# A change to a kernel

A Trainium2 kernel in Tile for eight cores. Each change is traced through the code before it is run; then its result is given, and at the end why.

## The reference

~~~python
import numpy as np
import jax
import jax.numpy as jnp
def _softmax(x, axis=-1):
    return jax.nn.softmax(x, axis=axis)
def _gelu(x):
    return jax.nn.gelu(x, approximate=True)
def _silu(x):
    return jax.nn.silu(x)
def _sigmoid(x):
    return jax.nn.sigmoid(x)
def _layernorm(x, axis=-1, eps=1e-05):
    m = jnp.mean(x, axis=axis, keepdims=True)
    v = jnp.var(x, axis=axis, keepdims=True)
    return (x - m) / jnp.sqrt(v + eps)
def _scatter_add(tgt, idx, src, axis=0):
    return tgt.at[idx].add(src)
def _segment_sum(src, seg, n):
    return jax.ops.segment_sum(src, seg, n)
kernel_name = 'mk_xattn_ffn_d1_seqx_r8_7d802f'
def setup_float32(seed: int=0):
    np.random.seed(seed)
    _w = jnp.asarray
    def _rec_inputs():
        import jax
        import jax.numpy as jnp
        _rk = jax.random.key(0)
        x = 7.22e-05 + 1 * jax.random.normal(jax.random.fold_in(_rk, 1), (8, 56, 128), jnp.float32)
        _lenS = 56 - jax.random.randint(jax.random.fold_in(_rk, 7), (8,), 0, max(1, 56 // 4) + 1, jnp.int32)
        _lenS2 = 1500 - jax.random.randint(jax.random.fold_in(_rk, 8), (8,), 0, max(1, 1500 // 4) + 1, jnp.int32)
        _ctx_768P = jax.random.normal(jax.random.fold_in(_rk, 11), (8, 16, 96), jnp.float32)
        _ctx_768c = jax.random.dirichlet(jax.random.fold_in(_rk, 511), 0.3 * jnp.ones((16,), jnp.float32), (8, 1500))
        _ctx_768t = jnp.einsum('bsk,bkd->bsd', _ctx_768c, _ctx_768P)
        _ctx_768t = _ctx_768t * jax.lax.rsqrt(jnp.mean(jnp.square(_ctx_768t)) + 1e-12) * 0.953939
        ctx_768 = 2.09791e-05 + 1.00001 * (_ctx_768t + 0.3 * jax.random.normal(jax.random.fold_in(_rk, 611), (8, 1500, 96), jnp.float32))
        return (x, ctx_768)
    x, ctx_768 = _rec_inputs()
    def _L0_xattn_setup():
        import jax, jax.numpy as jnp
        import numpy as np
        HEADS = 8
        DIM_HEAD = 64
        SCALE = DIM_HEAD ** (-0.5)
        key = jax.random.key(0)
        ks = jax.random.split(key, 7)
        b, n, m = (4, 256, 128)
        qd, cd, inner = (128, 96, HEADS * DIM_HEAD)
        s = lambda fan_in: 1.0 / np.sqrt(fan_in)
        return {'x': jax.random.normal(ks[0], (b, n, qd), jnp.float32), 'context': jax.random.normal(ks[1], (b, m, cd), jnp.float32), 'Wq': jax.random.normal(ks[2], (qd, inner), jnp.float32) * s(qd), 'Wk': jax.random.normal(ks[3], (cd, inner), jnp.float32) * s(cd), 'Wv': jax.random.normal(ks[4], (cd, inner), jnp.float32) * s(cd), 'Wout': jax.random.normal(ks[5], (inner, qd), jnp.float32) * s(inner), 'bout': jax.random.normal(ks[6], (qd,), jnp.float32) * 0.01}
    _L0_xattn_all = _L0_xattn_setup()
    _L0_xattn_in = {k: v for k, v in _L0_xattn_all.items() if k in ('Wq', 'Wk', 'Wv', 'Wout', 'bout')}
    del _L0_xattn_all
    def _L0_ffn_setup():
        import jax, jax.numpy as jnp
        import numpy as np
        QMAX = 127.0
        def _ste_round(v):
            return v + jax.lax.stop_gradient(jnp.round(v) - v)
        def _act_fake_quant(x, clip_factor):
            scale = jax.nn.sigmoid(clip_factor) * jnp.max(jnp.abs(x)) / QMAX
            return jnp.clip(_ste_round(x / scale), -QMAX - 1.0, QMAX) * scale
        def _weight_fake_quant(w):
            scale = jnp.max(jnp.abs(w), axis=1, keepdims=True) / QMAX
            return jnp.clip(_ste_round(w / scale), -QMAX - 1.0, QMAX) * scale
        key = jax.random.key(0)
        k1, k2, k3, k4 = jax.random.split(key, 4)
        B, S, H, I = (8, 1024, 128, 352)
        return {'x': jax.random.normal(k1, (B, S, H), dtype=jnp.float32), 'clip_x': jnp.full((1,), 4.0, dtype=jnp.float32), 'clip_down': jnp.full((1,), 4.0, dtype=jnp.float32), 'w_gate': jax.random.normal(k2, (I, H), dtype=jnp.float32) * 0.02, 'w_up': jax.random.normal(k3, (I, H), dtype=jnp.float32) * 0.02, 'w_down': jax.random.normal(k4, (H, I), dtype=jnp.float32) * 0.02}
    _L0_ffn_all = _L0_ffn_setup()
    _L0_ffn_in = {k: v for k, v in _L0_ffn_all.items() if k in ('clip_x', 'clip_down', 'w_gate', 'w_up', 'w_down')}
    del _L0_ffn_all
    return {'x': x, 'ctx_768': ctx_768, 'L0_xattn_Wq': _L0_xattn_in['Wq'], 'L0_xattn_Wk': _L0_xattn_in['Wk'], 'L0_xattn_Wv': _L0_xattn_in['Wv'], 'L0_xattn_Wout': _L0_xattn_in['Wout'], 'L0_xattn_bout': _L0_xattn_in['bout'], 'L0_ffn_clip_x': _L0_ffn_in['clip_x'], 'L0_ffn_clip_down': _L0_ffn_in['clip_down'], 'L0_ffn_w_gate': _L0_ffn_in['w_gate'], 'L0_ffn_w_up': _L0_ffn_in['w_up'], 'L0_ffn_w_down': _L0_ffn_in['w_down']}
def reference_float32(x, ctx_768, L0_xattn_Wq, L0_xattn_Wk, L0_xattn_Wv, L0_xattn_Wout, L0_xattn_bout, L0_ffn_clip_x, L0_ffn_clip_down, L0_ffn_w_gate, L0_ffn_w_up, L0_ffn_w_down):
    import jax
    import jax.numpy as jnp
    def _L0_xattn_ref(x, context, Wq, Wk, Wv, Wout, bout):
        import jax, jax.numpy as jnp
        import numpy as np
        HEADS = 8
        DIM_HEAD = 64
        SCALE = DIM_HEAD ** (-0.5)
        b, n, _ = x.shape
        m = context.shape[1]
        q = (x @ Wq).reshape(b, n, HEADS, DIM_HEAD)
        k = (context @ Wk).reshape(b, m, HEADS, DIM_HEAD)
        v = (context @ Wv).reshape(b, m, HEADS, DIM_HEAD)
        sim = jnp.einsum('bihd,bjhd->bhij', q, k) * SCALE
        attn = jax.nn.softmax(sim, axis=-1)
        out = jnp.einsum('bhij,bjhd->bihd', attn, v).reshape(b, n, HEADS * DIM_HEAD)
        return out @ Wout + bout
    def _L0_ffn_ref(x, clip_x, clip_down, w_gate, w_up, w_down):
        import jax, jax.numpy as jnp
        import numpy as np
        QMAX = 127.0
        def _ste_round(v):
            return v + jax.lax.stop_gradient(jnp.round(v) - v)
        def _act_fake_quant(x, clip_factor):
            scale = jax.nn.sigmoid(clip_factor) * jnp.max(jnp.abs(x)) / QMAX
            return jnp.clip(_ste_round(x / scale), -QMAX - 1.0, QMAX) * scale
        def _weight_fake_quant(w):
            scale = jnp.max(jnp.abs(w), axis=1, keepdims=True) / QMAX
            return jnp.clip(_ste_round(w / scale), -QMAX - 1.0, QMAX) * scale
        xq = _act_fake_quant(x, clip_x[0])
        gate = jnp.einsum('bsh,ih->bsi', xq, _weight_fake_quant(w_gate))
        up = jnp.einsum('bsh,ih->bsi', xq, _weight_fake_quant(w_up))
        h = _act_fake_quant(jax.nn.silu(gate) * up, clip_down[0])
        return jnp.einsum('bsi,hi->bsh', h, _weight_fake_quant(w_down))
    x = x + _L0_xattn_ref(_layernorm(x, axis=-1), ctx_768, L0_xattn_Wq, L0_xattn_Wk, L0_xattn_Wv, L0_xattn_Wout, L0_xattn_bout)
    x = x + _L0_ffn_ref(_layernorm(x, axis=-1), L0_ffn_clip_x, L0_ffn_clip_down, L0_ffn_w_gate, L0_ffn_w_up, L0_ffn_w_down)
    return x
_drawn_inputs = setup_float32
def setup_float32(seed=0):
    import zlib
    import numpy as np
    out = dict(_drawn_inputs(seed))
    spreads = {}
    factors = {'L0_xattn_bout': 5.997,
     'L0_ffn_w_gate': 5.712,
     'L0_ffn_w_up': 5.062,
     'L0_ffn_w_down': 5.111}
    for name, (base, spread) in spreads.items():
        noise = np.random.default_rng([zlib.crc32(name.encode()), seed]).standard_normal(out[name].shape)
        drawn = base * np.exp(spread * noise) if base else spread * noise
        out[name] = jnp.asarray(drawn.astype(out[name].dtype))
    for name, factor in factors.items():
        out[name] = (out[name] * factor).astype(out[name].dtype)
    return out
def setup_inputs():
    return {k: jnp.asarray(v).astype(jnp.bfloat16) for k, v in setup_float32(0).items()}
def reference(**inputs):
    out = reference_float32(**{k: v.astype(jnp.float32) for k, v in inputs.items()})
    return jax.tree.map(lambda v: v.astype(jnp.bfloat16), out)
~~~

## The kernel

This version passes the check below.

~~~python
import struct
from concourse import bass, mybir
from concourse.libnrt import PhysicalAddress, get_dma_mask_from_physical, logical_to_physical_core_id
F32 = mybir.dt.float32
BF = mybir.dt.bfloat16
FH = mybir.dt.float16
I32 = mybir.dt.int32
ALU = mybir.AluOpType
ACT = mybir.ActivationFunctionType
AX = mybir.AxisListType
ENG = mybir.EngineType
PSUM = bass.MemoryType.PSUM
N = 56
D = 128
CD = 96
H = 8
KP = 125
NJ = 12
EPS = 1e-5
HALF = 1536.0
HK = 700
ONES2 = struct.unpack("f", struct.pack("I", 0x3F803F80))[0]
SHIFT = 24.0
ZLO = 1.0
ZHI = 60000.0
CORES = 8
def input_shard_spec():
    batch = (("core_a", "core_b", "hbm"), None, None)
    return {"x": batch, "ctx_768": batch}
def kernel(tc, ins, outs):
    nc = tc.nc
    sb_cm = tc.tile_pool(name="sb", bufs=1)
    wk_cm = tc.tile_pool(name="wk", bufs=2)
    sim_cm = tc.tile_pool(name="ps_sim", bufs=2, space=PSUM)
    acc_cm = tc.tile_pool(name="ps_acc", bufs=2, space=PSUM)
    tp_cm = tc.tile_pool(name="ps_tp", bufs=2, space=PSUM)
    with sb_cm as sb, wk_cm as wk, sim_cm as ps_sim, acc_cm as ps_acc, tp_cm as ps_tp:
        kernel(nc, tc, ins, outs[0], sb, wk, ps_sim, ps_acc, ps_tp)
def kernel(nc, tc, ins, out, sb, wk, ps_sim, ps_acc, ps_tp):
    pe, act, dve, pool = nc.tensor, nc.scalar, nc.vector, nc.gpsimd
    def T(shape, dt, name):
        return sb.tile(shape, dt, name=name, tag=name)
    def PT(shape, dt, name):
        return ps_tp.tile(shape, dt, name=name, tag="tp")
    def PS(shape, dt, name):
        return ps_sim.tile(shape, dt, name=name, tag="sp")
    def PA(shape, dt, name):
        return ps_acc.tile(shape, dt, name=name, tag="acc")
    M1 = T([128, CORES, 1], F32, "M1")
    M2 = T([128, CORES, 1], F32, "M2")
    oall = T([N, 7, D], BF, "oall")
    warm = T([128, 128], BF, "warm")
    dve.memset(warm[:].bitcast(F32), 0.0)
    dve.memset(oall[:].rearrange("n b d -> n (b d)").bitcast(F32), 0.0)
    identf = T([128, 128], F32, "identf")
    pool.memset(identf[:], 1.0)
    pool.affine_select(out=identf[:], in_=identf[:], pattern=[[-1, 128]], compare_op=ALU.is_equal,
                       fill=0.0, base=0, channel_multiplier=1)
    x_sb = T([N, D], BF, "x_sb")
    wq = T([D, 512], BF, "wq")
    wkk = T([CD, 512], BF, "wkk")
    ctx = T([KP, NJ, CD], BF, "ctx")
    wv = T([CD, 512], BF, "wv")
    wo = T([128, 4, D], BF, "wo")
    w2 = T([128, 6, D], BF, "w2")
    wd = T([D, 352], BF, "wd")
    bb = T([N, D], BF, "bb")
    clips = T([128, 2], BF, "clips")
    with tc.collective(replica_groups=[list(range(CORES))], shared_outs=[M1[:], M2[:], oall[:]], sems=3) as cc, \
            tc.manual_schedule(engines={ENG.PE, ENG.Activation, ENG.DVE, ENG.Pool, ENG.SP}):
        nc.sync.dma_start(out=x_sb[:], in_=ins["x"][0])
        ctx_src = ins["ctx_768"][0].rearrange("(p j) d -> p j d", j=NJ)
        act.dma_start(out=wkk[:], in_=ins["L0_xattn_Wk"][:, :])
        nc.sync.dma_start(out=wq[:], in_=ins["L0_xattn_Wq"][:, :])
        nc.sync.dma_start(out=ctx[:, 0:4, :], in_=ctx_src[:, 0:4, :])
        nc.sync.dma_start(out=ctx[:, 4:12, :], in_=ctx_src[:, 4:12, :])
        nc.sync.dma_start(out=wv[:], in_=ins["L0_xattn_Wv"][:, :])
        nc.sync.dma_start(out=wo[:], in_=ins["L0_xattn_Wout"].rearrange("(c p) d -> p c d", p=128))
        for k, nm in enumerate(("L0_ffn_w_gate", "L0_ffn_w_up")):
            src = ins[nm]
            nc.sync.dma_start(out=w2[:, 3 * k:3 * k + 2, :], in_=src[0:256, :].rearrange("(c p) d -> p c d", p=128))
            nc.sync.dma_start(out=w2[:, 3 * k + 2, :], in_=src[224:352, :])
        nc.sync.dma_start(out=wd[:], in_=ins["L0_ffn_w_down"][:, :])
        act.preload_act_table_set("natural_log_exp_and_others")
        epsc = T([N, 1], F32, "epsc")
        dve.memset(epsc[:], EPS)
        ident = T([128, 128], BF, "ident")
        dve.tensor_copy(ident[:], identf[:])
        identh = T([128, 128], FH, "identh")
        dve.tensor_copy(identh[:], identf[:])
        ctxT = T([CD + 1, NJ * KP], BF, "ctxT")
        dve.memset(ctxT[CD:CD + 1, 0:HK].bitcast(F32), ONES2)
        qk = T([CD + 1, 8, N], FH, "qk")
        ones112 = T([112, 1], F32, "ones112")
        ctx1 = T([KP, NJ, 98], BF, "ctx1")
        pool.memset(qk[CD:CD + 1, :, :].rearrange("p h n -> p (h n)"), -SHIFT)
        pool.memset(ones112[:], 1.0)
        pool.memset(ctx1[:, :, CD:98], 1.0)
        pool.dma_start(out=bb[:], in_=ins["L0_xattn_bout"][:].partition_broadcast(N))
        pool.dma_start(out=clips[:, 0:1], in_=ins["L0_ffn_clip_x"][:].partition_broadcast(128))
        pool.dma_start(out=clips[:, 1:2], in_=ins["L0_ffn_clip_down"][:].partition_broadcast(128))
        wps = PA([128, 128], F32, "wps")
        def heat(n):
            for k in range(n):
                pe.matmul(wps[:], lhsT=warm[:], rhs=warm[:], start=True, stop=True)
        heat(23)
        st = T([N, 6], F32, "st")
        dve.bn_stats(out=st[:], in_=x_sb[:])
        mv = T([N, 2], F32, "mv")
        dve.bn_aggr(out=mv[:], in_=st[:])
        dve.memset(ctxT[CD:CD + 1, HK:].bitcast(F32), ONES2)
        lv = T([N, 1], F32, "lv")
        act.activation(out=lv[:], in_=mv[:, 1:2], func=ACT.Ln, bias=epsc[:])
        rs = T([N, 1], F32, "rs")
        act.activation(out=rs[:], in_=lv[:], func=ACT.Exp, scale=-0.5)
        xn = T([N, D], FH, "xn")
        dve.tensor_scalar(out=xn[:], in0=x_sb[:], scalar1=mv[:, 0:1], scalar2=rs[:], op0=ALU.subtract, op1=ALU.mult)
        pwk = PT([128, 4, CD], BF, "pwk")
        for c in range(4):
            pe.transpose(pwk[:, c, :], wkk[:, 128 * c:128 * c + 128], ident[0:CD, 0:CD])
        wkT = T([128, 4, CD], BF, "wkT")
        act.copy(wkT[:], pwk[:])
        heat(5)
        def ctx_group(g, pool_of):
            pc = pool_of([CD, 4, 128], BF, "pc%d" % g)
            for k in range(4):
                pe.transpose(pc[:, k, 0:KP], ctx[:, 4 * g + k, :], ident[0:KP, 0:KP])
            return pc
        def ctx_out(copy, g, pc):
            copy(ctxT[0:CD, 500 * g:500 * g + 500].rearrange("p (j n) -> p j n", j=4), pc[:, :, 0:KP])
        pxn = PT([D, N], FH, "pxn")
        pe.transpose(pxn[:], xn[:], identh[0:N, 0:N])
        xnT = T([D, N], FH, "xnT")
        dve.tensor_copy(xnT[:], pxn[:])
        pc0 = ctx_group(0, PS)
        pool.tensor_copy(ctx1[:, 0:4, 0:CD], ctx[:, 0:4, :])
        pool.tensor_copy(ctx1[:, 4:12, 0:CD], ctx[:, 4:12, :])
        qT = T([128, 4, N], FH, "qT")
        pq = [PT([128, 2, N], F32, "pq%d" % k) for k in range(2)]
        for c in range(4):
            pe.matmul(pq[c // 2][:, c % 2, :], lhsT=wq[:, 128 * c:128 * c + 128], rhs=xnT[:], start=True, stop=True)
        for s in range(2):
            rows = slice(64 * s, 64 * s + 64)
            dve.tensor_copy(qT[rows, 0:2], pq[0][rows])
            act.copy(qT[rows, 2:4], pq[1][rows])
        ctx_out(act.copy, 0, pc0)
        def fold_k(s, pool_of):
            pqk = [pool_of([CD, 2, N], F32, "pqk%d" % k) for k in range(2)]
            for c in range(4):
                pe.matmul(pqk[c // 2][:, c % 2, :], lhsT=wkT[64 * s:64 * s + 64, c, :], rhs=qT[64 * s:64 * s + 64, c, :],
                          start=True, stop=True)
            dve.tensor_copy(qk[0:CD, 4 * s:4 * s + 2, :], pqk[0][:])
            dve.tensor_copy(qk[0:CD, 4 * s + 2:4 * s + 4, :], pqk[1][:])
        fold_k(0, PA)
        pc1 = ctx_group(1, PS)
        pwv = PT([128, 4, CD], BF, "pwv")
        for c in range(4):
            pe.transpose(pwv[:, c, :], wv[:, 128 * c:128 * c + 128], ident[0:CD, 0:CD])
        wvT = T([128, 4, CD], BF, "wvT")
        dve.tensor_copy(wvT[:], pwv[:])
        pc2 = ctx_group(2, PT)
        ctx_out(act.copy, 1, pc1)
        ctx_out(dve.tensor_copy, 2, pc2)
        def sims(hf, g):
            sp = PS([KP, 2, 512], F32, "sp")
            for k in range(4):
                j = 4 * g + k
                pe.matmul(sp[:, k // 2, 224 * (k % 2):224 * (k % 2) + 224], lhsT=ctxT[:, KP * j:KP * j + KP],
                          rhs=qk[:, 4 * hf:4 * hf + 4, :].rearrange("p c n -> p (c n)"), start=True, stop=True)
            pr = wk.tile([KP, 2, 448], FH, name="pr", tag="pr", bufs=3)
            if (hf, g) in ((0, 0), (1, 2)):
                for b in range(2):
                    act.activation(out=pr[:, b, :], in_=sp[:, b, 0:448], func=ACT.Exp, scale=0.125)
            else:
                act.activation(out=pr[:], in_=sp[:, :, 0:448], func=ACT.Exp, scale=0.125)
            return pr
        def pv(acc, pr, g):
            for k in range(4):
                j = 4 * g + k
                for c in range(2):
                    lo = 224 * (k % 2) + 112 * c
                    pe.matmul(acc[:, c, :], lhsT=pr[:, k // 2, lo:lo + 112], rhs=ctx1[:, j, 0:97],
                              start=(j == 0 and c == 0), stop=(j == NJ - 1), skip_group_check=True)
        on = T([112, 4, CD], FH, "on")
        ot = T([CD, 4, 112], FH, "ot")
        rz = T([112, 4], F32, "rz")
        zc = T([112, 4], F32, "zc")
        bad = T([112, 4], F32, "bad")
        def scale_rows(acc, hf):
            sl = slice(2 * hf, 2 * hf + 2)
            dve.reciprocal(rz[:, sl], acc[:, :, CD])
            dve.tensor_tensor(out=on[:, sl, :], in0=acc[:, :, 0:CD],
                              in1=rz[:, sl].unsqueeze(2).to_broadcast([112, 2, CD]), op=ALU.mult)
        def check_rows(acc, hf):
            sl = slice(2 * hf, 2 * hf + 2)
            dve.tensor_scalar(out=zc[:, sl], in0=acc[:, :, CD], scalar1=ZHI, scalar2=None, op0=ALU.min)
            dve.scalar_tensor_tensor(out=bad[:, sl], in0=zc[:, sl], scalar=ZLO, in1=acc[:, :, CD],
                                     op0=ALU.max, op1=ALU.not_equal)
        def flip(hf):
            pot = PT([CD, 2, 112], FH, "pot")
            for c in range(2):
                pe.transpose(pot[:, c, :], on[:, 2 * hf + c, :], identh[0:112, 0:112])
            return pot
        def flip_out(hf, pot):
            dve.tensor_copy(ot[:, 2 * hf:2 * hf + 2, :], pot[:])
        wvo = T([CD, 8, D + 2], FH, "wvo")
        wom = T([128, 4, 2], FH, "wom")
        pool.memset(wom[:].rearrange("p c s -> p (c s)"), 0.0)
        def mean_o():
            src, n = wo, D
            while n > 1:
                n //= 2
                t = T([128, 4, n], F32, "wos%d" % n)
                pool.tensor_tensor(out=t[:], in0=src[:, :, 0:n], in1=src[:, :, n:2 * n], op=ALU.add)
                src = t
            for s in range(2):
                rows = slice(64 * s, 64 * s + 64)
                pool.tensor_scalar(out=wom[rows, :, s], in0=src[rows, :, 0], scalar1=-1.0 / D, scalar2=None, op0=ALU.mult)
        def fold_o(s):
            pw = PT([CD, 4, D], F32, "pw")
            for c in range(4):
                pe.matmul(pw[:, c, :], lhsT=wvT[64 * s:64 * s + 64, c, :], rhs=wo[64 * s:64 * s + 64, c, :],
                          start=True, stop=True)
            return pw
        def keep_o(s, pw):
            dve.tensor_copy(wvo[:, 4 * s:4 * s + 4, 0:D], pw[:])
        def fold_mean():
            pm = PA([CD, 4, 2], F32, "pom")
            for c in range(4):
                pe.matmul(pm[:, c, :], lhsT=wvT[:, c, :], rhs=wom[:, c, :], start=True, stop=True)
            return pm
        def keep_mean(pm):
            dve.tensor_copy(wvo[:, :, D].rearrange("p (s c) -> p c s", s=2), pm[:])
        def project(py, hf):
            for h in range(4 * hf, 4 * hf + 4):
                c, s = divmod(h, 2)
                pe.matmul(py[:], lhsT=ot[:, c, N * s:N * s + N], rhs=wvo[:, h, 0:D + 1], start=(h == 0), stop=(h == H - 1))
        xb = T([N, D], F32, "xb")
        xbs = T([N, 1], F32, "xbs")
        xbm = T([N, 1], F32, "xbm")
        x1 = T([N, D], F32, "x1")
        nm = T([N, 1], F32, "nm")
        xc = T([N, D], F32, "xc")
        sq = T([N, D], F32, "sq")
        ss = T([N, 1], F32, "ss")
        lv2 = T([N, 1], F32, "lv2")
        rs2 = T([N, 1], F32, "rs2")
        rm0 = T([N, 1], F32, "rm0")
        rm1 = T([N, 1], F32, "rm1")
        def residual_ln(py):
            dve.tensor_tensor(out=nm[:], in0=py[:, D:D + 1], in1=xbm[:], op=ALU.add)
            dve.tensor_tensor(out=x1[:], in0=py[:, 0:D], in1=xb[:], op=ALU.add)
            act.activation(out=sq[:], in_=x1[:], func=ACT.Square, bias=nm[:], accum_out=ss[:])
            dve.tensor_scalar(out=xc[:], in0=x1[:], scalar1=nm[:], scalar2=None, op0=ALU.add)
            act.activation(out=lv2[:], in_=ss[:], func=ACT.Ln, bias=epsc[:], scale=1.0 / D)
            act.activation(out=rs2[:], in_=lv2[:], func=ACT.Exp, scale=-0.5)
            dve.tensor_reduce(out=rm0[:], in_=xc[:], axis=AX.X, op=ALU.max, apply_absolute_value=True)
        def rowmax():
            dve.tensor_tensor(out=rm1[:], in0=rm0[:], in1=rs2[:], op=ALU.mult)
        amax = T([128, 6], F32, "amax")
        wsc = T([128, 6], F32, "wsc")
        winv = T([128, 6], F32, "winv")
        w2q = T([128, 6, D], FH, "w2q")
        w2T = T([D, 6, 128], FH, "w2T")
        chalf = T([128, N], FH, "chalf")
        pool.memset(chalf[:], -HALF)
        nhalf = T([128, 1], F32, "nhalf")
        pool.memset(nhalf[:], -HALF)
        def gu_max():
            dve.tensor_reduce(out=amax[:], in_=w2[:], axis=AX.X, op=ALU.max, apply_absolute_value=True)
        def gu_scale():
            dve.tensor_scalar(out=wsc[:], in0=amax[:], scalar1=1.0 / 127.0, scalar2=None, op0=ALU.mult)
            dve.reciprocal(winv[:], wsc[:])
        def gu_quant(c):
            pool.tensor_scalar(out=w2q[:, c, :], in0=w2[:, c, :], scalar1=winv[:, c:c + 1], scalar2=HALF,
                              op0=ALU.mult, op1=ALU.add)
        dmax = T([D, 1], F32, "dmax")
        dsc = T([D, 1], F32, "dsc")
        dinv = T([D, 1], F32, "dinv")
        dt_ = T([D, 352], FH, "dt_")
        wdq = T([D, 352], FH, "wdq")
        wdT = T([128, 3, D], FH, "wdT")
        ce = T([128, 2], F32, "ce")
        ce1 = T([128, 2], F32, "ce1")
        sg = T([128, 2], F32, "sg")
        idsc = T([128, 2, 128], F32, "idsc")
        def d_max():
            dve.tensor_reduce(out=dmax[:], in_=wd[:], axis=AX.X, op=ALU.max, apply_absolute_value=True)
        def d_scale():
            dve.tensor_scalar(out=dsc[:], in0=dmax[:], scalar1=1.0 / 127.0, scalar2=None, op0=ALU.mult)
            dve.reciprocal(dinv[:], dsc[:])
        def d_quant():
            pool.tensor_scalar(out=dt_[:], in0=wd[:], scalar1=dinv[:], scalar2=HALF, op0=ALU.mult, op1=ALU.add)
            pool.tensor_scalar(out=wdq[:], in0=dt_[:], scalar1=HALF, scalar2=dsc[:], op0=ALU.subtract, op1=ALU.mult)
        pool.tensor_tensor(out=xb[:], in0=x_sb[:], in1=bb[:], op=ALU.add)
        mean_o()
        acc0 = PA([112, 2, 97], F32, "acc0")
        p0 = sims(0, 0)
        p1 = sims(0, 1)
        fold_k(1, PT)
        pw = fold_o(0)
        keep_o(0, pw)
        gu_max()
        p2 = sims(0, 2)
        act.activation(out=ce[:], in_=clips[:], func=ACT.Exp, scale=-1.0)
        pool.tensor_scalar(out=ce1[:], in0=ce[:], scalar1=1.0, scalar2=127.0, op0=ALU.add, op1=ALU.mult)
        pv(acc0, p0, 0)
        p3 = sims(1, 0)
        pv(acc0, p1, 1)
        p4 = sims(1, 1)
        pm = fold_mean()
        gu_scale()
        d_max()
        keep_mean(pm)
        for c in range(6):
            gu_quant(c)
        pv(acc0, p2, 2)
        dve.tensor_reduce(out=xbs[:], in_=xb[:], axis=AX.X, op=ALU.add)
        scale_rows(acc0, 0)
        d_scale()
        check_rows(acc0, 0)
        dve.tensor_scalar(out=xbm[:], in0=xbs[:], scalar1=-1.0 / D, scalar2=None, op0=ALU.mult)
        dve.reciprocal(sg[:], ce1[:])
        d_quant()
        for k in range(2):
            pool.tensor_scalar(out=idsc[:, k, :], in0=identf[:], scalar1=sg[:, k:k + 1], scalar2=None, op0=ALU.mult)
        p5 = sims(1, 2)
        acc1 = PA([112, 2, 97], F32, "acc1")
        pv(acc1, p3, 0)
        pv(acc1, p4, 1)
        pw = fold_o(1)
        keep_o(1, pw)
        pot = flip(0)
        flip_out(0, pot)
        py = PA([N, D + 1], F32, "py")
        pv(acc1, p5, 2)
        project(py, 0)
        pw2 = PS([D, 8, 128], FH, "pw2")
        for c in range(6):
            pe.transpose(pw2[:, c, :], w2q[:, c, :], identh[:])
        act.activation(out=w2T[:], in_=pw2[:, 0:6, :], func=ACT.Identity, bias=nhalf[:])
        scale_rows(acc1, 1)
        pot = flip(1)
        check_rows(acc1, 1)
        flip_out(1, pot)
        pbad = PT([1, 4], F32, "pbad")
        pe.matmul(pbad[:], lhsT=ones112[:], rhs=bad[:], start=True, stop=True)
        project(py, 1)
        flag = T([1, 1], I32, "flag")
        dve.tensor_reduce(out=flag[:], in_=pbad[:], axis=AX.X, op=ALU.max)
        unsafe = nc.values_load(flag[0:1, 0:1], engines=[ENG.PE, ENG.Activation, ENG.DVE])
        residual_ln(py)
        rowmax()
        with tc.If(unsafe > 0, preferred_fallthrough_block=False):
            mx2 = T([112, 4, 2], F32, "mx2")
            mx = T([112, 4], F32, "mx")
            mrow = T([112, 4, CD + 1], FH, "mrow")
            dve.memset(mrow[:], 0.0)
            for c in range(4):
                ma = PS([112, 2, 512], F32, "ma")
                for k in range(2):
                    pe.matmul(ma[:, k, 0:500], lhsT=qk[0:CD, 2 * c:2 * c + 2, :].rearrange("p h n -> p (h n)"),
                              rhs=ctxT[0:CD, 500 * k:500 * k + 500], start=True, stop=True)
                dve.tensor_reduce(out=mx2[:, c, 0:1], in_=ma[:, :, 0:500], axis=AX.XY, op=ALU.max)
                mb = PS([112, 512], F32, "mb")
                pe.matmul(mb[:, 0:500], lhsT=qk[0:CD, 2 * c:2 * c + 2, :].rearrange("p h n -> p (h n)"),
                          rhs=ctxT[0:CD, 1000:1500], start=True, stop=True)
                dve.tensor_reduce(out=mx2[:, c, 1:2], in_=mb[:, 0:500], axis=AX.X, op=ALU.max)
            dve.tensor_reduce(out=mx[:], in_=mx2[:], axis=AX.X, op=ALU.max)
            dve.tensor_scalar(out=mrow[:, :, CD], in0=mx[:], scalar1=-1.0, scalar2=None, op0=ALU.mult)
            pmr = PT([CD + 1, 4, 112], FH, "pmr")
            for c in range(4):
                pe.transpose(pmr[:, c, :], mrow[:, c, :], identh[0:112, 0:112])
            dve.tensor_copy(qk[CD:CD + 1, :, :].rearrange("p h n -> p (h n)"),
                            pmr[CD:CD + 1, :, :].rearrange("p c n -> p (c n)"))
            pyb = None
            for hf in range(2):
                accb = PA([112, 2, 97], F32, "accb%d" % hf)
                for g in range(3):
                    pv(accb, sims(hf, g), g)
                scale_rows(accb, hf)
                flip_out(hf, flip(hf))
            pyb = PA([N, D + 1], F32, "pyb")
            project(pyb, 0)
            project(pyb, 1)
            residual_ln(pyb)
            rowmax()
        def broadcast_max(rm, P, name, M, k):
            prm = PT([128, P], F32, name + "p")
            pe.matmul(prm[:], lhsT=rm[:].to_broadcast([P, 128]), rhs=idsc[0:P, k, 0:P], start=True, stop=True)
            mine = T([128, 1], F32, name)
            dve.tensor_reduce(out=mine[:], in_=prm[:], axis=AX.X, op=ALU.max)
            return cc.remote_dma_broadcast_einops(M[:], mine[:], remote_sem=cc.sems[k], repeat="R p c -> S p R c")
        def chip_scale(name, M, k, inc):
            cc.wait_inc(cc.sems[k], inc, acquire=[M[:]])
            sx = T([128, 1], F32, name + "sx")
            dve.tensor_reduce(out=sx[:], in_=M[:], axis=AX.XY, op=ALU.max)
            inv = T([128, 1], F32, name + "inv")
            dve.reciprocal(inv[:], sx[:])
            return sx, inv
        def quant(dst, src, inv, shape, name):
            t = T(shape, F32, name + "t")
            dve.tensor_scalar(out=t[:], in0=src, scalar1=inv[:], scalar2=127.0, op0=ALU.mult, op1=ALU.min)
            dve.tensor_scalar(out=dst, in0=t[:], scalar1=-128.0, scalar2=HALF, op0=ALU.max, op1=ALU.add)
        inc1 = broadcast_max(rm1, N, "m1", M1, 0)
        x2 = T([N, D], F32, "x2")
        dve.tensor_scalar(out=x2[:], in0=xc[:], scalar1=rs2[:], scalar2=None, op0=ALU.mult)
        px2 = PT([D, N], F32, "px2")
        pe.transpose(px2[:], x2[:], identf[0:N, 0:N])
        act.preload_act_table_set("silu_and_others")
        pwd = PT([128, 3, D], FH, "pwd")
        for c, lo in enumerate((0, 128, 224)):
            pe.transpose(pwd[:, c, :], wdq[:, lo:lo + 128], identh[:])
        act.copy(wdT[:], pwd[:])
        pool.memset(wdT[0:32, 2, :], 0.0)
        pgu = [PS([128, 3, N], F32, "pg"), PS([128, 3, N], F32, "pu")]
        for k in range(2):
            for c in range(3):
                pe.matmul(pgu[k][:, c, :], lhsT=w2T[:, 3 * k + c, :], rhs=chalf[:], start=(c == 0), stop=False,
                          skip_group_check=True)
        sx, inv1 = chip_scale("a", M1, 0, inc1)
        xq = T([D, N], FH, "xq")
        quant(xq[:], px2[:], inv1, [D, N], "qa")
        sgu = T([128, 6], F32, "sgu")
        dve.tensor_scalar(out=sgu[:], in0=wsc[:], scalar1=sx[:], scalar2=None, op0=ALU.mult)
        for k in range(2):
            for c in range(3):
                pe.matmul(pgu[k][:, c, :], lhsT=w2T[:, 3 * k + c, :], rhs=xq[:], start=False, stop=(c == 2),
                          skip_group_check=True)
        sl = T([128, 3, N], F32, "sl")
        hh = T([128, 3, N], F32, "hh")
        for c in range(3):
            act.activation(out=sl[:, c, :], in_=pgu[0][:, c, :], func=ACT.Silu, scale=sgu[:, c:c + 1])
            dve.scalar_tensor_tensor(out=hh[:, c, :], in0=pgu[1][:, c, :], scalar=sgu[:, 3 + c:4 + c],
                                     in1=sl[:, c, :], op0=ALU.mult, op1=ALU.mult)
        po = PT([N, D], F32, "po")
        for c in range(3):
            pe.matmul(po[:], lhsT=chalf[:], rhs=wdT[:, c, :], start=(c == 0), stop=False, skip_group_check=True)
        rmh = T([128, 1], F32, "rmh")
        dve.tensor_reduce(out=rmh[:], in_=hh[:], axis=AX.XY, op=ALU.max, apply_absolute_value=True)
        inc2 = broadcast_max(rmh, 128, "m2", M2, 1)
        sh, inv2 = chip_scale("b", M2, 1, inc2)
        hq = T([128, 3, N], FH, "hq")
        quant(hq[:], hh[:], inv2, [128, 3, N], "qb")
        for c in range(3):
            pe.matmul(po[:], lhsT=hq[:, c, :], rhs=wdT[:, c, :], start=False, stop=(c == 2), skip_group_check=True)
        fin = T([N, D], BF, "fin")
        dve.scalar_tensor_tensor(out=fin[:], in0=po[:], scalar=sh[0:N, :], in1=x1[:], op0=ALU.mult, op1=ALU.add)
        for arm in tc.SwitchCoreId([ENG.Pool], n=512):
            rank = arm.logical % CORES
            base = arm.logical - rank
            def phys(r):
                return logical_to_physical_core_id((base + r) % 128, arm.node_id_4 & 1, trn_type="TRN2")
            root = phys(0)
            if rank == 0:
                total = sum(bin(get_dma_mask_from_physical(phys(r), root)).count("1") for r in range(1, CORES))
                cc.wait_inc(cc.sems[2], total, acquire=[oall[:]])
            else:
                cc.remote_dma(oall[:, rank - 1, :], fin[:], remote_sem=cc.sems[2],
                              pid=PhysicalAddress.from_phys(root).pnc, routing_id=arm.pa.rid,
                              dma_engine_mask=get_dma_mask_from_physical(arm.pa.phys, root))
    nc.sync.dma_start(out=out[0], in_=fin[:])
    nc.sync.dma_start(out=out[1:8].rearrange("b n d -> n b d"), in_=oall[:])
~~~

## The check

Each version is built for the chip and then run in the instruction-level simulator with its race detector on. The run must end, and the outputs must be finite and agree with the reference within bounds. A version can fail by a data race, a semaphore race, a deadlock, NaN or inf, wrong values, a read of memory that it has not written, or a refusal by the build. The simulator fills memory that was never written with NaN and refuses most reads of bytes that still belong to an earlier tile. Tile gives a tile its slot at its first write; tiles of one tag take their slots in the order in which the code first writes them, while other ready work may be reordered; a deadlock over slots is found when the kernel is built.

## Change 1, to the kernel above

~~~diff
--- before.py
+++ after.py
@@ -48,10 +48,9 @@
         return ps_acc.tile(shape, dt, name=name, tag="acc")
     M1 = T([128, CORES, 1], F32, "M1")
     M2 = T([128, CORES, 1], F32, "M2")
-    oall = T([N, 7, D], BF, "oall")
+    oall = nc.dram_tensor("oall", [7, N, D], BF)
     warm = T([128, 128], BF, "warm")
     dve.memset(warm[:].bitcast(F32), 0.0)
-    dve.memset(oall[:].rearrange("n b d -> n (b d)").bitcast(F32), 0.0)
     identf = T([128, 128], F32, "identf")
     pool.memset(identf[:], 1.0)
     pool.affine_select(out=identf[:], in_=identf[:], pattern=[[-1, 128]], compare_op=ALU.is_equal,
@@ -66,7 +65,7 @@
     wd = T([D, 352], BF, "wd")
     bb = T([N, D], BF, "bb")
     clips = T([128, 2], BF, "clips")
-    with tc.collective(replica_groups=[list(range(CORES))], shared_outs=[M1[:], M2[:], oall[:]], sems=3) as cc, \
+    with tc.collective(replica_groups=[list(range(CORES))], shared_outs=[M1[:], M2[:], oall[:, :, :]], sems=3) as cc, \
             tc.manual_schedule(engines={ENG.PE, ENG.Activation, ENG.DVE, ENG.Pool, ENG.SP}):
         nc.sync.dma_start(out=x_sb[:], in_=ins["x"][0])
         ctx_src = ins["ctx_768"][0].rearrange("(p j) d -> p j d", j=NJ)
@@ -446,7 +445,8 @@
             pe.matmul(po[:], lhsT=hq[:, c, :], rhs=wdT[:, c, :], start=False, stop=(c == 2), skip_group_check=True)
         fin = T([N, D], BF, "fin")
         dve.scalar_tensor_tensor(out=fin[:], in0=po[:], scalar=sh[0:N, :], in1=x1[:], op0=ALU.mult, op1=ALU.add)
-        for arm in tc.SwitchCoreId([ENG.Pool], n=512):
+        nc.sync.dma_start(out=out[0], in_=fin[:])
+        for arm in tc.SwitchCoreId([ENG.Pool, ENG.SP], n=512):
             rank = arm.logical % CORES
             base = arm.logical - rank
             def phys(r):
@@ -454,10 +454,9 @@
             root = phys(0)
             if rank == 0:
                 total = sum(bin(get_dma_mask_from_physical(phys(r), root)).count("1") for r in range(1, CORES))
-                cc.wait_inc(cc.sems[2], total, acquire=[oall[:]])
+                cc.wait_inc(cc.sems[2], total, acquire=[oall[:, :, :]])
+                nc.sync.dma_start(out=out[1:8], in_=oall[:, :, :])
             else:
-                cc.remote_dma(oall[:, rank - 1, :], fin[:], remote_sem=cc.sems[2],
+                cc.remote_dma(oall[rank - 1], fin[:], remote_sem=cc.sems[2],
                               pid=PhysicalAddress.from_phys(root).pnc, routing_id=arm.pa.rid,
                               dma_engine_mask=get_dma_mask_from_physical(arm.pa.phys, root))
-    nc.sync.dma_start(out=out[0], in_=fin[:])
-    nc.sync.dma_start(out=out[1:8].rearrange("b n d -> n b d"), in_=oall[:])
~~~

### Trace

**Step 1. The hunks.**
- Hunk 1: `oall` changes from an SBUF tile `[56, 7, 128]` bf16 to `nc.dram_tensor("oall", [7, N, D], BF)`. Its zero `memset` on VectorE goes. SBUF tag `oall` disappears, 7·128·2 = 1792 bytes per partition.
- Hunk 2: `shared_outs` gets `oall[:, :, :]`, a DRAM access pattern, beside the SBUF tiles `M1` and `M2`.
- Hunk 3: the store of `out[0]` moves before the switch. The switch now covers `[ENG.Pool, ENG.SP]`.
- Hunk 4: rank 0 waits on `cc.sems[2]` with `acquire=[oall[:, :, :]]`, then stores `out[1:8]` from inside its arm. Other ranks send to `oall[rank - 1]`. The two trailing stores go.
- No PSUM bank or PSUM tag changes.

**Step 2. Shapes and indices.** Rank 1 writes `oall[0]`, rank 4 writes `oall[3]`, rank 7 writes `oall[6]`. Each slice is `[56, 128]`, the shape of `fin[:]`, 14336 bytes. Rank 0 stores `oall[:, :, :]`, `[7, 56, 128]`, into `out[1:8]`, also `[7, 56, 128]`. Batch r lands in `out[r]`, since `out[1 + (r - 1)]` is `out[r]`. The old form had n before b and rearranged the output; the new form has the same order on both sides. Indices agree. No two ranks share a slice, and rank 0 uses none.

**Step 3. Does the removed memset leave a read of unwritten bytes?** Earlier every core stored `oall`, and on ranks 1 to 7 only the memset had written it. Now the only reader is `nc.sync.dma_start(out=out[1:8], in_=oall[:, :, :])` in the arm `if rank == 0`. Seven senders cover all seven slices there, so every byte has a writer before an ordered read. That read no longer needs the zeros.

**Step 4. What do ranks 1 to 7 leave in `out[1:8]`?** Nothing writes those rows there now; formerly they got zeros. Zeros could not match the reference on those ranks, because batch rows of a full result are nonzero. A check comparing every core's eight rows would have refused the passing version, so values in those rows were not compared with the reference. Whether those rows are still tested for finiteness is not printed. A small risk of NaN remains open.

**Step 5. Semaphore count.** `total` sums the ones in `get_dma_mask_from_physical(phys(r), root)` for r = 1 to 7. Each sender uses `dma_engine_mask=get_dma_mask_from_physical(arm.pa.phys, root)`, the same function on its own physical id. The lines are unchanged, so expected and sent increments use the same masks. `cc.sems[0]` and `cc.sems[1]` belong to `M1` and `M2`, so no foreign increment meets the third wait. Can the semaphore pass before the data lands in HBM? The Trainium skill, DMA page, says the increment is a strongly ordered write, landing only after every earlier write of that engine. The full count therefore covers all engines' data.

**Step 6. Order from wait to store.** The old arm ran on Pool alone and the store on SP followed the switch. The new arm spans both engines. `acquire=[oall[:, :, :]]` marks `oall` as written at the wait, and the SP store names the same range. If the dependency tracker follows this raw DRAM tensor, the store waits for the acquiring instruction. It is not a pool tile, and the tracker is described by tile access history, so an edge for it is not shown by any printed line. A missing edge would let SP read while peers write, a data race. This stays possible rather than certain.

**Step 7. The moved `out[0]` store.** `fin` is written by `scalar_tensor_tensor` on VectorE immediately before; `nc.sync.dma_start(out=out[0], in_=fin[:])` reads it, and the Pool send also reads it. Two reads do not conflict, and SBUF tag `fin` has no later writer. The destinations `out[0]` and `out[1:8]` are disjoint. SP was already listed in `tc.manual_schedule`, so its presence in the switch is not a new engine. Ranks 1 to 7 have no SP work in the arm, and rank 0's SP waits only for senders that never wait on rank 0's arm. No cycle appears.

**Step 8. Is a DRAM destination legal for this remote send?** The call is `cc.remote_dma(oall[rank - 1], fin[:], ..., pid=PhysicalAddress.from_phys(root).pnc, routing_id=arm.pa.rid, ...)`. The sender names its own `oall` handle plus the peer's core id. For an SBUF tile that is sufficient: every core runs the same program, the tile has one offset, and the peer id selects another SBUF base. A DRAM tensor has no such fixed offset. The DMA page states that entry 0 of a NEFF's DGE table is the SBUF base and DRAM entries start at 1, so a DRAM address comes from the sender's own table. Nothing in the call gives the address of rank 0's `oall`.

Two cores also share one HBM stack. The tensor is declared with no kind or space that would make it shared. The skill does mention remote DMAs into HBM, so the hardware can carry them; the question is whether this call can name the target.

**Step 9. Consequence of step 8.** Either the builder resolves a DRAM handle of `shared_outs` on the peer, and the transfer is sound by steps 2 to 6, or it cannot form the address. In the second case the natural point is a refusal when the collective or the remote send is built. A silent write into the sender's own `oall` would instead leave rank 0 reading unwritten DRAM.

**Step 10. Weighing.** The indices, count and removal of the zeros hold. The riskiest new access is the remote write to `oall[rank - 1]` in DRAM, and no printed line supplies the peer's address. A refusal comes before anything runs and ranks first. Next come a race on `oall` from an untracked DRAM read and NaN in the unwritten rows of ranks 1 to 7. A pass remains plausible if DRAM shared outputs are supported. The forecast is a build refusal, with moderate confidence.

Verdict before the run: the build refuses it (chance of passing: 36 in 100).

### Result

The version passed the check.

## Why change 1 passed

A near version produced NaN or inf:

~~~text
concourse.bass_interp.WorkerFailure: Worker process crashed during simulation: 2 (exit code 1), 3 (exit code 1), 4 (exit code 1), 5 (exit code 1), 7 (exit code 1), 8 (exit code 1)
Worker 2 raised bass_rust.NonfiniteError: oall has 50176 nan elements, 100%
(The other workers' errors are in this exception's `raised`, and on stderr.)
~~~

From that version to this one:

~~~diff
--- before.py
+++ after.py
@@ -50,8 +50,6 @@
     M2 = T([128, CORES, 1], F32, "M2")
     oall = nc.dram_tensor("oall", [7, N, D], BF)
-    zer = T([N, D], BF, "zer")
     warm = T([128, 128], BF, "warm")
     dve.memset(warm[:].bitcast(F32), 0.0)
-    dve.memset(zer[:], 0.0)
     identf = T([128, 128], F32, "identf")
     pool.memset(identf[:], 1.0)
@@ -448,5 +446,6 @@
         fin = T([N, D], BF, "fin")
         dve.scalar_tensor_tensor(out=fin[:], in0=po[:], scalar=sh[0:N, :], in1=x1[:], op0=ALU.mult, op1=ALU.add)
-        for arm in tc.SwitchCoreId([ENG.Pool], n=512):
+        nc.sync.dma_start(out=out[0], in_=fin[:])
+        for arm in tc.SwitchCoreId([ENG.Pool, ENG.SP], n=512):
             rank = arm.logical % CORES
             base = arm.logical - rank
@@ -457,8 +456,7 @@
                 total = sum(bin(get_dma_mask_from_physical(phys(r), root)).count("1") for r in range(1, CORES))
                 cc.wait_inc(cc.sems[2], total, acquire=[oall[:, :, :]])
+                nc.sync.dma_start(out=out[1:8], in_=oall[:, :, :])
             else:
                 cc.remote_dma(oall[rank - 1], fin[:], remote_sem=cc.sems[2],
                               pid=PhysicalAddress.from_phys(root).pnc, routing_id=arm.pa.rid,
                               dma_engine_mask=get_dma_mask_from_physical(arm.pa.phys, root))
-    nc.sync.dma_start(out=out[0], in_=fin[:])
-    nc.sync.dma_start(out=out[1:8], in_=oall[:, :, :])
~~~

The easiest place to break was the read of `oall`, because this version never initialises that tensor: on ranks 1 to 7 nobody writes it. What keeps it right is that `nc.sync.dma_start(out=out[1:8], in_=oall[:, :, :])` stands inside `if rank == 0:`, after `cc.wait_inc(cc.sems[2], total, acquire=[oall[:, :, :]])`. The wait itself holds no engine; the acquire makes this later SP read wait for `total`, by which time all seven slices have landed. `ENG.SP` in the switch lets that store sit in the arm.

The near version declares the same tensor and sends with the same `oall[rank - 1]`, but stores `oall[:, :, :]` after the switch, on every core. Its message, `oall has 50176 nan elements, 100%`, counts 7·56·128 = 50176: the whole tensor, unwritten. Worker 2 raised it, and six workers are listed as crashed. Its `zer` memset fills an SBUF tile that none of the shown lines copies into `oall`.

The deciding rule, never-written memory is NaN, comes from the stated check and the message. The pass also shows that the builder accepts a DRAM destination in `cc.remote_dma` and that the DRAM read is ordered.

On a chip. No chip run of this version is shown, and a pass in the simulator leaves that open.

The trace in hindsight. Step 8 went wrong: "A DRAM tensor has no such fixed offset", and "Nothing in the call gives the address of rank 0's `oall`". The DGE-table entry says how one NEFF numbers its entries; the step turned it into a limit on the collective's send. But `oall[:, :, :]` stands in `shared_outs`, where the collective is told which buffers peers write, and the skill, as the step itself noted, mentions remote DMAs into HBM. Steps 9 and 10 built the refusal on that unknown behaviour.

Step 6 left open an edge that the acquire of `oall[:, :, :]` supplies; the race it feared is not in this version. Its picture of an "acquiring instruction" is also off: the wait executes nothing, and the store carries the wait.

Step 3 had the real cause right: the only reader is rank 0's arm, and seven senders cover seven slices. Step 4's remaining NaN worry about ranks 1 to 7's output rows did not materialise in the check. Steps 2, 5 and 7 hold.

To carry over. When a collective's landing buffer loses its initialisation, list on which cores it is written and make sure that only those cores read it, after the wait that acquires it. Do not forecast a refusal from an addressing rule alone.
